# A change to a kernel

A Trainium2 kernel in raw Bass. Each change is traced through the code before it is run; then its result is given, and at the end why.

## The inputs

From the reference program:

~~~python
kernel_name = 'mk_seq_preln_d1_jaxref_r4_7a8758'
~~~

The reference program's inputs, by name, type and shape:

~~~text
L0_attn_x_bld: float32 [2, 2048, 256]
L0_attn_Wq: float32 [256, 16, 64]
L0_attn_Wkv_down: float32 [256, 64]
L0_attn_Wk_up: float32 [64, 16, 64]
L0_attn_Wv_up: float32 [64, 16, 64]
L0_attn_Wout: float32 [16, 64, 256]
L0_ffn_router_W: float32 [2, 256, 6]
L0_ffn_router_b: float32 [2, 6]
L0_ffn_gate_bias: float32 [2, 6]
L0_ffn_exp_Wup: float32 [6, 256, 256]
L0_ffn_exp_bup: float32 [6, 256]
L0_ffn_exp_Wg: float32 [6, 256, 256]
L0_ffn_exp_bg: float32 [6, 256]
L0_ffn_exp_Wdown: float32 [6, 256, 256]
L0_ffn_exp_bdown: float32 [6, 256]
L0_ffn_share_Wup: float32 [256, 512]
L0_ffn_share_bup: float32 [512]
L0_ffn_share_Wg: float32 [256, 256]
L0_ffn_share_bg: float32 [256]
L0_ffn_share_Wdown: float32 [256, 256]
L0_ffn_share_bdown: float32 [256]
L0_ffn_norm_w: float32 [2, 256]
~~~

## The kernel

This version passes the check below. Parts that the changes do not touch are left out, as marked.

~~~python
from contextlib import ExitStack
import numpy as np
import concourse.bass as bass
from concourse import mybir
F32 = mybir.dt.float32
F32R = mybir.dt.float32r
ALU = mybir.AluOpType
ACT = mybir.ActivationFunctionType
AX = mybir.AxisListType
P = 128
B, L, D = 2, 2048, 256
H, HD, LD = 16, 64, 64
E, I = 6, 256
# ... lines 14 to 17 left out
TPB = BLK // P
QB = L // BLK
KT = L // P
PAIRS = H // 2
NBLK = B * QB
# ... lines 23 to 25 left out
DMA = 16
SCORE_STEPS = [(qb, kt) for qb in range(QB) for kt in range(TPB * (qb + 1))]
MAX_STEPS = [(TPB * qb + j, c) for qb in range(QB) for j in range(TPB) for c in range(qb + 1)]
STEPS = len(SCORE_STEPS)
# ... lines 30 to 44 left out
        S = {n: ctx.enter_context(nc.semaphore("w_" + n)) for n in names}
# ... lines 46 to 50 left out
        ps = T["ps"]
# ... lines 52 to 181 left out
        S = {n: ctx.enter_context(nc.semaphore("a_" + n)) for n in names}
# ... lines 183 to 194 left out
        sums = sb("sums", [P, QB, TPB])
# ... lines 196 to 201 left out
        ps, xh, xl, kh, kl, va, vc = (T[k] for k in ("ps", "xt_hi", "xt_lo", "k_hi", "k_lo", "v_hi", "v_lo"))
# ... lines 203 to 287 left out
                def turn(p, more, first=False):
                    for half in range(2):
                        for qb in range(QB):
                            divide(p, half, qb)
                            if half or qb:
                                store(p, half - (qb == 0), (qb - 1) % QB)
                            elif not first:
                                store(p - 1, 1, QB - 1)
                            if more and (half, qb) == (0, 2):
                                stage(p + 2, FIRST_JOBS + NJOBS * p + 8)
# ... lines 298 to 542 left out
                def turn(p, first, last):
                    for s in range(2 * STEPS):
                        if not ON_DVE[s]:
                            make_lo(pool, p, s, first, S["lo_pool"])
                        for n, (_, head, qb) in splits_at(s, last):
                            split_lo(head % 2, qb, FIRST_SPLITS + NSPLITS * p + n,
                                     POOL_LOS * p + los_before(s + 1, False))
# ... lines 550 to 700 left out
        "ps": ctx.enter_context(nc.psum_tensor("ps", [P, 8, BLK], F32)),
# ... lines 702 to 711 left out
        "xt_hi": sb("xt_hi", [P, DT, L], F32R), "xt_lo": sb("xt_lo", [P, DT, L], F32R),
# ... lines 713 to 717 left out
JT = QB * TPB
TILES = (TOP * L - E) // P + E
SLOTS = TILES * P
# ... lines 721 to 726 stand in the diff
# ... lines 727 to 733 left out
                 "counts", "counted", "assign", "slots", "tiles",
# ... lines 735 to 742 left out
        S = {n: ctx.enter_context(nc.semaphore("f_" + n)) for n in names}
        ps, ident = W["ps"], W["ident"]
# ... lines 745 to 751 left out
        xcur, yg, x1t, wk = F["xcur"], F["yg"], F["x1t"], F["wk"]
        staging = xcur[:, 1].rearrange("p q j d -> p (q j d)").rearrange("p (s n) -> p s n", s=2)
        y_raw = yg[:, :].rearrange("p (k n) -> p k n", n=BLK)
        gath = yg[:, :].rearrange("p (k a d) -> p k a d", a=2, d=D)
# ... lines 756 to 762 left out
# ... lines 763 to 769 stand in the diff
# ... lines 770 to 782 left out
        with nc.Block() as block:
            @block.sync
            def _(sp):
# ... lines 786 to 800 left out
                def store_acc(r):
                    sp.wait_ge(S["acc"], 2 * r + 2)
                    sp.dma_start(acc_dram[r], accw[:, :, :]).then_inc(S["acc_stored"], DMA)
# ... lines 804 to 824 left out
                def load_tile(t):
# ... lines 826 to 832 stand in the diff
# ... lines 833 to 835 left out
                def store_tile(t):
                    b, s = t // TILES % 2, t % TILES
                    sp.wait_ge(S["t_out"], t + 1)
                    sp.dma_start(e_slots[b][s * P:(s + 1) * P, :], eo[:, t % 4]).then_inc(S[f"eo_stored{t % 4}"], DMA)
                def load_acc(r):
# ... lines 841 to 847 stand in the diff
                        sp.wait_ge(S["scaled"], TPB * (r - 1))
                    elif r >= 10:
                        sp.wait_ge(S[f"stored{r % 2}"], DMA * TPB * ((r - 10) // 2 + 1))
# ... lines 851 to 856 stand in the diff
                        sp.dma_start(out_v[r - 8][:, j, :], accr[:, r % 2, j, :]).then_inc(S[f"stored{r % 2}"], DMA)
# ... lines 858 to 861 left out
                up, down = stage_parts(1)
# ... lines 863 to 885 left out
                for r in blocks(0):
# ... lines 887 to 896 left out
# ... lines 897 to 910 stand in the diff
# ... lines 911 to 925 left out
# ... lines 926 to 939 stand in the diff
                    sp.wait_ge(S[f"stored{k}"], DMA * TPB * 4)
            @block.tensor
            def _(pe):
                def project(r):
# ... lines 944 to 947 left out
                    for pair in range(PAIRS):
                        pe.wait_ge(S["y_hi"], PAIRS * r + pair + 1)
                        pe.wait_ge(S["y_lo_odd" if pair % 2 else "y_lo_even"], PAIRS // 2 * r + pair // 2 + 1)
                        for j in range(TPB):
                            for n, (a, b) in enumerate(((y_hi, 0), (y_hi, 1), (y_lo, 0))):
                                mm = pe.matmul(ps[:, j // 2, (j % 2) * D:(j % 2 + 1) * D], a[:, pair % 4, j * P:(j + 1) * P],
# ... lines 954 to 965 stand in the diff
                            pe.wait_ge(S["x_norm"], TPB * r + j + 1)
                        else:
                            pe.wait_ge(S["scaled"], TPB * (r - 8) + j + 1)
                        for dt in range(DT):
                            mm = pe.transpose(ps[:, T_BANK + dt, j * P:(j + 1) * P], xcur[:, b, q, j, dt * P:(dt + 1) * P], ident[:, :])
                    mm.then_inc(S["turned"], 1)
                def route(r):
# ... lines 973 to 977 left out
                    for j in range(TPB):
                        terms = [(x, b, dt) for x, b in ((0, 0), (0, 1), (1, 0)) for dt in range(DT)]
                        for n, (x, b, dt) in enumerate(terms):
# ... lines 981 to 989 stand in the diff
                            pe.wait_ge(S["gated"], 4 * r + k - 1)
# ... lines 991 to 1006 left out
                        mm.then_inc(S["up"], 1)
# ... lines 1008 to 1017 stand in the diff
                        pe.wait_ge(S["bias_sum"], r + 2)
                    for m in range(2):
                        pe.wait_ge(S["g_hi"], 2 * r + m + 1)
                        pe.wait_ge(S["g_lo"], 2 * r + m + 1)
                    for j in range(TPB):
                        terms = [(g, b, it) for g, b in ((0, 0), (0, 1), (1, 0)) for it in range(2)]
                        for n, (g, b, it) in enumerate(terms):
                            mm = pe.matmul(ps[:, DOWN_BANK + j // 2, (j % 2) * D:(j % 2 + 1) * D], gg[:, g, it, j * P:(j + 1) * P],
                                           sdn[:, b, it, :], start=n == 0, stop=n == len(terms) - 1)
# ... lines 1027 to 1037 stand in the diff
                    pe.wait_ge(S["small_in"], small_total)
# ... lines 1039 to 1049 left out
                def make_experts(r):
# ... lines 1051 to 1055 left out
                    for k in range(2):
# ... lines 1057 to 1063 left out
                        for it in range(2):
                            mm = pe.matmul(ps[0:E, DOWN_BANK, 0:D], W["exp_up_bias"][:, it, e, :], gate[:, it, :],
                                           start=k == 0 and it == 0, stop=k == 1 and it == 1)
# ... lines 1067 to 1082 stand in the diff
                    if s == 0:
                        pe.wait_ge(S["tiles"], g + 1)
# ... lines 1085 to 1091 stand in the diff
                        mm = pe.transpose(ps[:, TX + t % 2, dt * P:(dt + 1) * P], xg[:, t % 4, dt * P:(dt + 1) * P], ident[:, :])
# ... lines 1093 to 1108 left out
                def turn_gated(t):
                    pe.wait_ge(S["t_g"], t + 1)
                    if t % (2 * TILES) >= 2:
                        pe.wait_ge(S["t_glo"], t - 1)
# ... lines 1113 to 1119 stand in the diff
                def tile_down(t):
                    pe.wait_ge(S["t_ghi"], t + 1)
                    pe.wait_ge(S["t_glo"], t + 1)
# ... lines 1123 to 1137 left out
                def tiles(c):
                    first, end = 2 * TILES * c, 2 * TILES * (c + 1)
                    turn_tile(first)
                    turn_tile(first + 1)
# ... lines 1142 to 1147 stand in the diff
                            turn_gated(t - 1)
# ... lines 1149 to 1165 stand in the diff
                    i = pair // 2
                    act.wait_ge(S[f"y_in{i % 2}"], DMA * (2 * r + i // 2 + 1))
                    if PAIRS * r + pair >= 4:
                        act.wait_ge(S["proj"], PAIRS * r + pair - 3)
# ... lines 1170 to 1175 stand in the diff
                    act.wait_ge(S["up"], 4 * r + k + 1)
                    if r:
                        act.wait_ge(S["g_sum"], 2 * r)
                    act.activation(ss[:, k, :], ps[:, 2 * (k % 2) + 1, :], ACT.Silu,
                                   bias=W["share_b_gate2"][:, k:k + 1]).then_inc(S["silu"], 1)
# ... lines 1181 to 1183 left out
                def g_hi(r):
                    for m in range(2):
                        act.wait_ge(S["g_sum"], 2 * r + m + 1)
                        if r:
                            act.wait_ge(S["down"], 2 * r)
                        act.activation(gg[:, 0, m, :], g0[:, m, :], ACT.Copy).then_inc(S["g_hi"], 1)
# ... lines 1190 to 1216 left out
                def block_of(r):
# ... lines 1218 to 1230 stand in the diff
# ... lines 1231 to 1251 left out
                def tile_out(t):
                    act.wait_ge(S["t_down"], t + 1)
                    if t >= 4:
# ... lines 1255 to 1261 stand in the diff
                        act.wait_ge(S["squared"], u)
                    act.activation(F["junk"][:, :], accr[:, u // 4 % 2, u % 4, :], ACT.Square,
                                   accum_out=F["sums"][:, u // 4 % 2, u % 4:u % 4 + 1]).then_inc(S["squared"], 1)
# ... lines 1265 to 1296 left out
                for r in blocks(1):
                    if 9 <= r < 13:
                        for u in range(16 + 4 * (r - 9), 20 + 4 * (r - 9)):
# ... lines 1300 to 1306 stand in the diff
# ... lines 1307 to 1313 left out
                def g_lo(r):
                    for m in range(2):
                        pool.wait_ge(S["g_hi"], 2 * r + m + 1)
                        pool.tensor_tensor(gg[:, 1, m, :], g0[:, m, :], f32(gg[:, 0, m, :]), ALU.subtract).then_inc(S["g_lo"], 1)
                def scatter(g, n):
                    b, j, k = g % 2, n // 2, n % 2
                    if n == 0:
                        pool.wait_ge(S["slots"], g + 1)
                    if g == 0 and n == 0:
# ... lines 1323 to 1336 stand in the diff
                def rms(r):
                    pool.wait_ge(S["scale_var"], r + 1)
                    if r >= 2:
                        pool.wait_ge(S["scaled"], TPB * (r - 1))
                    pool.tensor_tensor(F["rms"][:, r % 2, :], F["rms_var"][:, :], W["minus_half"][:, :], ALU.pow).then_inc(S["scale"], 1)
                def block_of(r):
# ... lines 1343 to 1346 left out
                    if r + 2 < 8:
# ... lines 1348 to 1358 stand in the diff
                    if g in (0, 2):
                        for k in range((n[q] + n[q + 1]) // 2, n[q + 1]):
                            scatter(g, k)
                    if 8 <= r < 12:
                        for u in range(16 + 4 * (r - 8), 20 + 4 * (r - 8)):
                            gather(u)
                def tiles(c):
# ... lines 1366 to 1376 stand in the diff
                    rms(8 * c + 3)
# ... lines 1378 to 1389 left out
                pool.affine_select(out=W["before"][:, :], in_=W["before"][:, :], compare_op=ALU.is_gt, fill=0.0,
                                   base=0, pattern=[[1, P]], channel_multiplier=-1).then_inc(S["filled"], 1)
# ... lines 1392 to 1399 left out
# ... lines 1400 to 1409 stand in the diff
# ... lines 1410 to 1413 left out
                def residual(r):
                    dve.wait_ge(S[f"x_in{r % 2}"], DMA * (r // 2 + 1))
                    for k in range(2):
                        dve.wait_ge(S["proj"], PAIRS * r + PAIRS)
                        two = x1t[:, r % 2, 2 * k:2 * k + 2, :]
# ... lines 1419 to 1438 left out
                def xt_lo(r):
                    for dt in range(DT):
                        dve.wait_ge(S["xt_hi"], 2 * r + dt + 1)
                        dve.tensor_tensor(xt[:, 1, dt, :], ps[:, T_BANK + dt, :], f32(xt[:, 0, dt, :]), ALU.subtract).then_inc(S["xt_lo"], 1)
# ... lines 1443 to 1460 left out
                    dve.tensor_tensor(eq[:, :, :, :], eq[:, :, :, :], W["earlier"][:, :, :, :], ALU.mult).then_inc(S["route"], 1)
# ... lines 1462 to 1475 left out
                def weigh(r):
                    b, q = part(r)
                    js = slice(TPB * q, TPB * (q + 1))
                    dve.wait_ge(S["tanh"], r + 1)
                    dve.tensor_scalar(F["mix"][:, b, 0, js], F["tanh"][:, :], 0.5, 0.5, ALU.mult, ALU.add).then_inc(S["route"], 1)
# ... lines 1481 to 1533 stand in the diff
                    dve.wait_ge(S["gated"], 4 * r + 3 + m)
# ... lines 1535 to 1545 stand in the diff
                    up, down = stage_parts(1)
                    dve.wait_ge(S["w_hi"], 1)
                    dve.tensor_tensor(sup[:, 1, 0].rearrange("p n t i -> p (n t i)"), up.rearrange("p n t i -> p (n t i)"),
# ... lines 1549 to 1579 left out
                def bias_lo():
                    dve.wait_ge(S["bias_hi"], 1)
                    dve.tensor_tensor(W["bias"][32:32 + E, :], W["exp_biases"][:, :], f32(W["bias"][0:E, :]), ALU.subtract).then_inc(S["bias_lo"], 1)
# ... lines 1583 to 1592 stand in the diff
                    row = accr[:, u // 4 % 2, u % 4, :]
                    dve.wait_ge(S["add_a"], u + 1)
                    dve.scalar_tensor_tensor(out=row, in0=gath[:, u % 4, 1, :], scalar=F["mix"][:, g % 2, 1, j:j + 1], in1=row,
                                             op0=ALU.mult, op1=ALU.add).then_inc(S["add_b"], 1)
                def variance(r):
                    dve.wait_ge(S["squared"], TPB * (r + 1))
                    if r:
                        dve.wait_ge(S["scale"], r)
                    dve.tensor_scalar(F["rms_var"][:, :], F["sums"][:, r % 2, :], 1.0 / D, RMS_EPS, ALU.mult, ALU.add).then_inc(S["scale_var"], 1)
                def normalize(r):
                    b, q = part(r)
                    c = r // 8
                    dve.wait_ge(S["scale"], r + 1)
                    for j in range(TPB):
                        row = accr[:, r % 2, j, :]
                        out = row if c else xcur[:, b, q, j, :]
                        dve.scalar_tensor_tensor(out=out, in0=row, scalar=F["rms"][:, r % 2, j:j + 1], in1=W["norm_w"][:, c, :],
                                                 op0=ALU.mult, op1=ALU.mult).then_inc(S["scaled"], 1)
                    if c:
                        dve.wait_ge(S[f"x1_in{r % 2}"], DMA * ((r - 8) // 2 + 1))
                        for j in range(TPB):
                            row = accr[:, r % 2, j, :]
                            dve.wait_ge(S["scaled"], TPB * r + j + 1)
                            dve.tensor_tensor(row, row, x1t[:, r % 2, j, :], ALU.add).then_inc(S["out_ready"], 1)
                def block_of(r):
# ... lines 1618 to 1627 left out
# ... lines 1628 to 1643 stand in the diff
# ... lines 1644 to 1646 left out
                    if r == 2:
# ... lines 1648 to 1656 stand in the diff
                    dve.wait_ge(S["t_hi"], t + 1)
                    dve.tensor_tensor(tx[:, t % 2, 1].rearrange("p t n -> p (t n)"), ps[:, TX + t % 2, 0:D],
                                      f32(tx[:, t % 2, 0].rearrange("p t n -> p (t n)")), ALU.subtract).then_inc(S["t_lo"], 1)
# ... lines 1660 to 1663 left out
                    dve.tensor_tensor(eg[:, t % 2, :], ps[:, TU + t % 2, 0:I], es[:, t % 2, :], ALU.mult).then_inc(S["t_g"], 1)
# ... lines 1665 to 1668 left out
                def tiles(c):
# ... lines 1670 to 1672 left out
# ... lines 1673 to 1682 stand in the diff
                            add_second(u)
                            if u % 4 == 0 and u % JT:
# ... lines 1685 to 1714 left out
                xt_lo(8)
# ... lines 1716 to 1727 stand in the diff
# ... lines 1728 to 1733 left out
def build_mixture(nc, W, w, y_dram, out):
# ... lines 1735 to 1737 left out
    x1_dram = nc.dram_tensor("x1_kept", [NBLK, P, TPB, D], F32).ap()
    with ExitStack() as ctx:
        def sb(name, shape, dt=F32):
            return ctx.enter_context(nc.sbuf_tensor(name, shape, dt))
        W = dict(W)
# ... lines 1743 to 1752 left out
        W["earlier"] = sb("earlier", [P, TPB, E, E])
        W["before"], W["all"] = sb("before", [P, P]), sb("all", [P, P])
        W["count"], W["steps"], W["own"] = sb("count", [P, TILES]), sb("steps", [P, JT]), sb("own", [P, 1])
        F = {"yy": sb("yy", [P, 2, 4, BLK], F32R), "xt": sb("xt", [P, 2, DT, BLK], F32R), "gg": sb("gg", [P, 2, 2, BLK], F32R),
             "pick": sb("pick", [P, 2, TILES], F32R),
             "xcur": sb("xcur", [P, 2, QB, TPB, D]), "yg": sb("yg", [P, 4 * BLK]), "x1t": sb("x1t", [P, 2, TPB, D]),
# ... lines 1759 to 1761 left out
             "sums": sb("sums_sq", [P, 2, TPB]), "rms": sb("rms", [P, 2, TPB]), "rms_var": sb("rms_var", [P, TPB]),
# ... lines 1763 to 1765 left out
             "first": sb("first", [P, 2, JT, E]), "second": sb("second", [P, 2, JT, E]), "chosen": sb("chosen", [P, 2, JT, E]),
             "mix": sb("mix", [P, 2, 2, JT]), "ranks": sb("ranks", [P, 2, JT * E]),
             "run0": sb("run0", [P, 24, E]), "run1": sb("run1", [P, 24, E]),
             "large": sb("large", [P, E, JT]), "ntile": sb("ntile", [P, E]), "lower": sb("lower", [P, E, E]),
             "base_t": sb("base_t", [P, E]), "base_s": sb("base_s", [P, E]), "place": sb("place", [P, JT, E]),
             "picked": sb("picked", [P, JT, E]), "slot_f": sb("slot_f", [P, 2, JT]), "slot_i": sb("slot_i", [P, 2, 2, JT], I32),
             "over": sb("over", [P, TILES, E - 1]), "tile_f": sb("tile_f", [P, TILES]), "tile_i": sb("tile_i", [P, 2, TILES], I32),
# ... lines 1773 to 1828 left out
~~~

## The check

Each version is built for the chip and then run in the instruction-level simulator with its race detector on. The run must end, and the outputs must be finite and agree with the reference within bounds. A version can fail by a data race, a semaphore race, a deadlock, NaN or inf, wrong values, a read of memory that it has not written, or a refusal by the build. The simulator fills memory that was never written with NaN and refuses most reads of bytes that still belong to an earlier tile. The race detector takes semaphore waits and drains, with what follows from them, as order. Queue order serves between TensorE's matmuls and transposes, except in the row-tile case below; on another engine it does not order a compute instruction's write after an earlier compute instruction's read, whatever the distance. It also counts as data races, when nothing orders them, two engines on one PSUM bank and 32-partition quadrant, reads included; two matmuls from different row tiles of one tiling mode into one bank and quadrant; and two Pool instructions in which different Q7 cores both read or both write the same 16 partitions, the cores being counted from each operand's start partition. A wait on an engine's compute instruction covers its earlier compute instructions. Most reads of SBUF or PSUM bytes last written under another tensor's name are refused, padding included.

## Change 1, to the kernel above

~~~diff
--- before.py
+++ after.py
@@ -721,6 +721,7 @@
 PREP = ["share_up", "share_gate0", "share_gate1", "share_down"] + [f"{k}{e}" for e in range(E) for k in ("up", "gate")] + [
     f"down{e}" for e in range(E)]
 SPLIT = {name: n + 1 for n, name in enumerate(PREP)}
+LATE = (14, 15)
 def build_tokens(nc, W, F, w, x_v, out_v, y_v, x_slots, e_slots, acc_dram, x1_dram):
     with ExitStack() as ctx:
         names = ["small_in", "stage0", "stage1", "filled", "zeroed", "cleared",
@@ -763,7 +764,7 @@
         xt, gg, accw, accr = F["xt"], F["gg"], F["accw"], F["accr"]
         sup, sdn, wu = W["sup"], W["sdn"], W["wu"]
         full = slice(None)
-        T_BANK, DOWN_BANK = 6, 4
+        T_BANK, DOWN_BANK, COUNT_BANK = 6, 4, 2
         TU, TX, TG, TD = 0, 2, 4, 6
         small = ["router_b", "gate_bias", "norm_w", "exp_biases", "exp_up_bias", "share_b_down", "share_b_up", "share_b_gate"]
         small_total = DMA * (len(small) + ROUNDS)
@@ -826,7 +827,7 @@
                     if t % TILES == 0:
                         sp.wait_ge(S[f"scattered{t // TILES}"], DMA * 2 * JT)
                     if t % (2 * TILES) == 0:
-                        last = 8 * (t // (2 * TILES)) + 8
+                        last = LATE[0] if t else 8
                         sp.wait_ge(S["gated"], 4 * last)
                         sp.wait_ge(S["g_sum"], 2 * last)
                     if t >= 4:
@@ -841,7 +842,7 @@
                     if r == 0:
                         sp.wait_ge(S["acc_stored"], DMA * 8)
                     elif r == 8:
-                        sp.wait_ge(S["acc_stored"], DMA * 16)
+                        sp.wait_ge(S["acc_stored"], DMA * LATE[0])
                         sp.wait_ge(S["x1_stored0"], DMA * 4)
                         sp.wait_ge(S["x1_stored1"], DMA * 4)
                     if 2 <= r < 10:
@@ -851,6 +852,9 @@
                     sp.dma_start(accr[:, r % 2], acc_dram[r]).then_inc(S[f"acc_in{r % 2}"], DMA)
                     if r >= 8:
                         sp.dma_start(x1t[:, r % 2], x1_dram[r - 8]).then_inc(S[f"x1_in{r % 2}"], DMA)
+                def load_x1(r):
+                    sp.wait_ge(S[f"stored{r % 2}"], DMA * TPB * ((r - 10) // 2 + 1))
+                    sp.dma_start(x1t[:, r % 2], x1_dram[r - 8]).then_inc(S[f"x1_in{r % 2}"], DMA)
                 def store_out(r):
                     for j in range(TPB):
                         sp.wait_ge(S["out_ready"], TPB * (r - 8) + j + 1)
@@ -897,14 +901,17 @@
                     if r in (0, 1):
                         load_expert(2 * r + 2)
                         load_expert(2 * r + 3)
+                    if r:
+                        store_acc(r - 1)
                     if r == 6:
                         for e in range(E):
                             load_down(e)
-                    store_acc(r)
                 def tiles(c):
                     first = 2 * TILES * c
                     for t in range(first, first + 3):
                         load_tile(t)
+                    if c == 0:
+                        store_acc(7)
                     for t in range(first, first + 2 * TILES):
                         if t + 3 < first + 2 * TILES:
                             load_tile(t + 3)
@@ -926,14 +933,15 @@
                 for r in blocks(1):
                     if r < 12:
                         load_acc(r - 4)
-                    store_acc(r)
+                    if r - 1 in range(8, 14):
+                        store_acc(r - 1)
                 tiles(1)
                 load_acc(12)
                 load_acc(13)
                 store_out(12)
-                load_acc(14)
+                load_x1(14)
                 store_out(13)
-                load_acc(15)
+                load_x1(15)
                 store_out(14)
                 store_out(15)
                 for k in range(2):
@@ -954,12 +962,14 @@
                                                nn[:, b, pair, :], start=pair == 0 and n == 0 and j % 2 == 0,
                                                stop=pair == PAIRS - 1 and n == 2, skip_group_check=True)
                         mm.then_inc(S["proj"], 1)
-                def turn(r):
+                def turn(r, n):
                     if r == 8:
                         pe.wait_ge(S["t_out"], 2 * TILES)
-                    elif r:
-                        pe.wait_ge(S["logits"], r)
-                        pe.wait_ge(S["xt_lo"], 2 * r)
+                    elif n == 16:
+                        pe.wait_ge(S["t_out"], 4 * TILES)
+                    elif n:
+                        pe.wait_ge(S["logits"], min(n, 16))
+                        pe.wait_ge(S["xt_lo"], 2 * n)
                     b, q = part(r)
                     for j in range(TPB):
                         if r < 8:
@@ -981,9 +991,18 @@
                             mm = pe.matmul(ps[:, T_BANK, j * 8:j * 8 + E], xt[:, x, dt, j * P:(j + 1) * P],
                                            W["router"][:, b, c, dt, :], start=n == 0, stop=n == len(terms) - 1)
                     mm.then_inc(S["routed"], 1)
-                def shared_up(r):
-                    for k in range(4):
+                def shared_up(r, ks):
+                    for k in ks:
                         n, m = k // 2, k % 2
+                        if r in LATE and k == 0:
+                            pe.wait_ge(S["xt_hi"], 2 * r + 6)
+                            pe.wait_ge(S["xt_lo"], 2 * r + 6)
+                        if r == LATE[0] and k == 0:
+                            pe.wait_ge(S["t_g"], 4 * TILES)
+                        if r == LATE[0] and k == 1:
+                            pe.wait_ge(S["t_lo"], 4 * TILES)
+                        if k == 1 and r and r % QB == 0:
+                            pe.wait_ge(S["counted"], r // QB)
                         if k >= 2:
                             pe.wait_ge(S["gated"], 4 * r + k - 1)
                         elif r:
@@ -1008,10 +1027,10 @@
                 def shared_down(r):
                     if r == 8:
                         pe.wait_ge(S["t_glo"], 2 * TILES)
+                    elif r == LATE[0]:
+                        pe.wait_ge(S["t_glo"], 4 * TILES)
                     elif r:
                         pe.wait_ge(S["acc"], 2 * r)
-                    if r % QB == QB - 1:
-                        pe.wait_ge(S["counted"], r // QB + 1)
                     if r == 0:
                         pe.wait_ge(S["share_bias"], 1)
                     if r < 3:
@@ -1027,11 +1046,11 @@
                         if j % 2:
                             mm.then_inc(S["down"], 1)
                 def count(g):
-                    pe.wait_ge(S["acc"], 2 * (QB * g + QB - 1))
+                    pe.wait_ge(S["gated"], 4 * min(QB * g + QB, LATE[0]))
                     pe.wait_ge(S["route"], ROUTE_STEPS * (QB * g + QB - 1) + 9)
                     mask = F["chosen"][:, g % 2].rearrange("p j e -> p (j e)")
-                    pe.matmul(ps[:, DOWN_BANK, 0:JT * E], W["before"][:, :], mask, start=True, stop=True)
-                    pe.matmul(ps[:, DOWN_BANK, JT * E:2 * JT * E], W["all"][:, :], mask, start=True, stop=True).then_inc(S["counts"], 1)
+                    pe.matmul(ps[:, COUNT_BANK, 0:JT * E], W["before"][:, :], mask, start=True, stop=True)
+                    pe.matmul(ps[:, COUNT_BANK, JT * E:2 * JT * E], W["all"][:, :], mask, start=True, stop=True).then_inc(S["counts"], 1)
                 def make_shared():
                     up_t, gate = stage_parts(0)
                     pe.wait_ge(S["stage0"], 2 * DMA)
@@ -1067,16 +1086,22 @@
                         mm.then_inc(S["made"], 1)
                 def block_of(r):
                     route(r)
-                    shared_up(r)
+                    if r not in LATE:
+                        shared_up(r, range(3))
+                    if r == LATE[0]:
+                        shared_down(r - 1)
                     if (r + 1) % 8:
-                        turn(r + 1)
+                        turn(r + 1, r + 1)
+                    if r not in LATE:
+                        shared_up(r, (3,))
+                        if r % 8:
+                            shared_down(r - 1)
                     if r + 2 < 8:
                         project(r + 2)
                     if r < 3:
                         make_experts(r)
                     if r % QB == QB - 1:
                         count(r // QB)
-                    shared_down(r)
                 expert = {}
                 def turn_tile(t):
                     g, s = t // TILES, t % TILES
@@ -1085,7 +1110,9 @@
                     if t >= 2:
                         pe.wait_ge(S["t_lo"], t - 1)
                     if t == 2 * TILES:
-                        pe.wait_ge(S["gated"], 4 * 16)
+                        pe.wait_ge(S["gated"], 4 * LATE[0])
+                    if t % (2 * TILES) == 0:
+                        pe.wait_ge(S["counted"], t // TILES + 2)
                     expert[t] = pe.value_load(F["tile_i"][0:1, g % 2, s:s + 1], min_val=0, max_val=E - 1)
                     pe.wait_ge(S[f"xg_in{t % 4}"], DMA * (t // 4 + 1))
                     for dt in range(DT):
@@ -1113,7 +1140,7 @@
                     elif t < 2:
                         pe.wait_ge(S["acc"], 2 * 8)
                     else:
-                        pe.wait_ge(S["acc"], 2 * 16)
+                        pe.wait_ge(S["acc"], 2 * LATE[0])
                     for it in range(2):
                         mm = pe.transpose(ps[:, TG + t % 2, it * P:(it + 1) * P], eg[:, t % 2, it * P:(it + 1) * P], ident[:, :])
                     mm.then_inc(S["t_turned"], 1)
@@ -1142,6 +1169,8 @@
                     for t in range(first, end + 2):
                         if t < end:
                             tile_up(t)
+                        if t == 0:
+                            shared_down(7)
                         if t - 2 >= first:
                             tile_down(t - 2)
                         if first <= t - 1 < end:
@@ -1149,17 +1178,25 @@
                         if t + 2 < end:
                             turn_tile(t + 2)
                 project(0)
-                turn(0)
+                turn(0, 0)
                 make_shared()
                 project(1)
                 for r in blocks(0):
                     block_of(r)
                 pe.wait_ge(S["bias_lo"], 1)
                 tiles(0)
-                turn(8)
+                turn(8, 8)
                 for r in blocks(1):
                     block_of(r)
                 tiles(1)
+                turn(14, 16)
+                shared_up(14, range(3))
+                turn(15, 17)
+                shared_up(14, (3,))
+                shared_up(15, (0, 1))
+                shared_down(14)
+                shared_up(15, (2, 3))
+                shared_down(15)
             @block.scalar
             def _(act):
                 def split_y(r, pair):
@@ -1170,6 +1207,12 @@
                     act.activation(y_hi[:, pair % 4, :], y_raw[:, pair % 4, :], ACT.Copy).then_inc(S["y_hi"], 1)
                 def xt_hi(r):
                     act.wait_ge(S["turned"], r + 1)
+                    if r == 17:
+                        act.wait_ge(S["up"], 4 * 15)
+                    elif r < 15:
+                        act.wait_ge(S["up"], 4 * r)
+                    else:
+                        act.wait_ge(S["routed"], r)
                     for dt in range(DT):
                         act.activation(xt[:, 0, dt, :], ps[:, T_BANK + dt, :], ACT.Copy).then_inc(S["xt_hi"], 1)
                 def silu(r, k):
@@ -1218,13 +1261,16 @@
                     if r + 2 < 8:
                         for pair in range(4):
                             split_y(r + 2, pair)
-                    silu(r, 0)
+                    if r not in LATE:
+                        silu(r, 0)
                     tanh(r)
-                    for k in range(1, 4):
-                        silu(r, k)
-                    g_hi(r)
+                    if r not in LATE:
+                        for k in range(1, 4):
+                            silu(r, k)
                     if (r + 1) % 8:
                         xt_hi(r + 1)
+                    if r not in LATE:
+                        g_hi(r)
                     if r + 2 < 8:
                         for pair in range(4, PAIRS):
                             split_y(r + 2, pair)
@@ -1255,7 +1301,10 @@
                         act.wait_ge(S[f"eo_stored{t % 4}"], DMA * (t // 4))
                     act.activation(eo[:, t % 4, :], ps[:, TD + t % 2, 0:D], ACT.Copy).then_inc(S["t_out"], 1)
                 def square(u):
-                    act.wait_ge(S["add_b"], u + 1)
+                    if u // TPB in LATE:
+                        act.wait_ge(S["acc"], u // 2 + 1)
+                    else:
+                        act.wait_ge(S["add_b"], u + 1)
                     if u >= 8:
                         act.wait_ge(S["scale_var"], u // TPB - 1)
                     if u:
@@ -1300,7 +1349,21 @@
                             square(u)
                     block_of(r)
                 tiles(1)
-                for u in range(48, 64):
+                xt_hi(16)
+                silu(14, 0)
+                silu(14, 1)
+                silu(14, 2)
+                silu(14, 3)
+                xt_hi(17)
+                g_hi(14)
+                for u in range(48, 52):
+                    square(u)
+                silu(15, 0)
+                silu(15, 1)
+                silu(15, 2)
+                silu(15, 3)
+                g_hi(15)
+                for u in range(52, 64):
                     square(u)
             @block.gpsimd
             def _(pool):
@@ -1323,14 +1386,14 @@
                         pool.wait_ge(S["cleared"], 2 * DMA)
                     pool.indirect_dma_start(out=x_slots[b], out_offset=bass.IndirectOffsetOnAxis(F["slot_i"][:, b, k, j:j + 1], axis=0),
                                             in_=xcur[:, b, j // TPB, j % TPB, :], in_offset=None).then_inc(S[f"scattered{g}"], DMA)
-                def gather(u):
+                def gather(u, ks=(0, 1)):
                     g, j = u // JT, u % JT
-                    if j == 0:
+                    if j == 0 and 0 in ks:
                         for k in range(4):
                             pool.wait_ge(S[f"eo_stored{k}"], DMA * len([t for t in range(TILES * (g + 1)) if t % 4 == k]))
                     if u >= 4:
                         pool.wait_ge(S["add_b"], u - 3)
-                    for k in range(2):
+                    for k in ks:
                         pool.indirect_dma_start(out=gath[:, u % 4, k, :], out_offset=None, in_=e_slots[g % 2],
                                                 in_offset=bass.IndirectOffsetOnAxis(F["slot_i"][:, g % 2, k, j:j + 1], axis=0)
                                                 ).then_inc(S[f"gathered{u % 4}"], DMA)
@@ -1348,11 +1411,12 @@
                         y_lo_odd(r + 2, 1)
                         y_lo_odd(r + 2, 3)
                     g, q = r // QB - 1, r % QB
-                    n = [0, 8, 20, 32, 32]
+                    n = [0, 8, 20, 32, 32] if r < 8 else [0, 14, 26, 32, 32]
                     if g in (0, 2):
                         for k in range(n[q], (n[q] + n[q + 1]) // 2):
                             scatter(g, k)
-                    g_lo(r)
+                    if r not in LATE:
+                        g_lo(r)
                     if r + 2 < 8:
                         y_lo_odd(r + 2, 5)
                         y_lo_odd(r + 2, 7)
@@ -1366,11 +1430,14 @@
                     first = 2 * TILES * c
                     for t in range(first, first + 2 * TILES):
                         i = t - first
-                        if 2 <= i < 34:
-                            scatter(2 * c + 1, i - 2)
-                        k = i - TILES
-                        if k >= 2 and k % 2 == 0 and (k - 2) // 2 < JT:
-                            gather(32 * c + (k - 2) // 2)
+                        for n in range(2 * JT):
+                            if 5 + n - n // 6 == i:
+                                pool.wait_ge(S["t_up"], t)
+                                scatter(2 * c + 1, n)
+                        k = i - TILES - 2
+                        if 0 <= k < 2 * JT:
+                            pool.wait_ge(S["t_up"], t)
+                            gather(32 * c + k // 2, (k % 2,))
                         r = norm_at(t + 1, c)
                         if r is not None:
                             rms(r)
@@ -1400,10 +1467,21 @@
                 for r in blocks(1):
                     block_of(r)
                 tiles(1)
-                for u in range(48, 64):
+                for u in range(48, 52):
                     gather(u)
-                    if u % 4 == 3 and u >= 55:
-                        rms(u // 4 - 1)
+                g_lo(14)
+                for u in range(52, 54):
+                    gather(u)
+                rms(12)
+                for u in range(54, 58):
+                    gather(u)
+                rms(13)
+                for u in range(58, 60):
+                    gather(u)
+                g_lo(15)
+                for u in range(60, 64):
+                    gather(u)
+                rms(14)
                 rms(15)
             @block.vector
             def _(dve):
@@ -1481,53 +1559,59 @@
                     dve.tensor_scalar(F["mix"][:, b, 1, js], F["tanh"][:, :], -0.5, 0.5, ALU.mult, ALU.add).then_inc(S["route"], 1)
                 def take_counts(g):
                     dve.wait_ge(S["counts"], g + 1)
-                    dve.tensor_copy(F["ranks"][:, :, :].rearrange("p a n -> p (a n)"), ps[:, DOWN_BANK, 0:2 * JT * E]).then_inc(S["counted"], 1)
-                def assign(g):
-                    b = g % 2
-                    base = ASSIGN_STEPS * g
-                    def done(ins, n):
-                        ins.then_inc(S["assign"], 1)
-                        dve.wait_ge(S["assign"], base + n)
+                    dve.tensor_copy(F["ranks"][:, :, :].rearrange("p a n -> p (a n)"), ps[:, COUNT_BANK, 0:2 * JT * E]).then_inc(S["counted"], 1)
+                def assigned(g, n, ins):
+                    ins.then_inc(S["assign"], 1)
+                    dve.wait_ge(S["assign"], ASSIGN_STEPS * g + n)
+                def total_before(g):
                     runs = [F["run0"], F["run1"]]
-                    local = F["ranks"][:, 0, :].rearrange("p (j e) -> p j e", e=E)
                     total = F["ranks"][:, 1, :].rearrange("p (j e) -> p j e", e=E)
                     dve.wait_ge(S["counted"], g + 1)
-                    done(dve.tensor_copy(runs[0][:, 8:24, :], total), 1)
+                    assigned(g, 1, dve.tensor_copy(runs[0][:, 8:24, :], total))
                     for n, k in enumerate((1, 2, 4, 8)):
                         old, new = runs[n % 2], runs[(n + 1) % 2]
-                        done(dve.tensor_tensor(new[:, 8:24, :], old[:, 8:24, :], old[:, 8 - k:24 - k, :], ALU.add), 2 + n)
-                    sums = runs[0]
-                    large, ntile, base_t = F["large"], F["ntile"], F["base_t"]
-                    done(dve.tensor_scalar(W["steps"][:, 0:JT], W["count"][:, 0:JT], float(P), None, ALU.mult), 6)
-                    done(dve.tensor_tensor(large[:, :, :], sums[:, 23, :, None].broadcast_to([P, E, JT]),
-                                           W["steps"][:, None, 0:JT].broadcast_to([P, E, JT]), ALU.is_gt), 7)
-                    done(dve.tensor_reduce(ntile[:, :], large[:, :, :], AX.X, ALU.add), 8)
-                    done(dve.tensor_tensor(F["lower"][:, :, :], W["earlier"][:, 0, :, :], ntile[:, None, :].broadcast_to([P, E, E]), ALU.mult), 9)
-                    done(dve.tensor_reduce(base_t[:, :], F["lower"][:, :, :], AX.X, ALU.add), 10)
+                        assigned(g, 2 + n, dve.tensor_tensor(new[:, 8:24, :], old[:, 8:24, :], old[:, 8 - k:24 - k, :], ALU.add))
+                def first_tiles(g):
+                    large, ntile = F["large"], F["ntile"]
+                    assigned(g, 6, dve.tensor_scalar(W["steps"][:, 0:JT], W["count"][:, 0:JT], float(P), None, ALU.mult))
+                    assigned(g, 7, dve.tensor_tensor(large[:, :, :], F["run0"][:, 23, :, None].broadcast_to([P, E, JT]),
+                                                     W["steps"][:, None, 0:JT].broadcast_to([P, E, JT]), ALU.is_gt))
+                    assigned(g, 8, dve.tensor_reduce(ntile[:, :], large[:, :, :], AX.X, ALU.add))
+                    assigned(g, 9, dve.tensor_tensor(F["lower"][:, :, :], W["earlier"][:, 0, :, :],
+                                                     ntile[:, None, :].broadcast_to([P, E, E]), ALU.mult))
+                    assigned(g, 10, dve.tensor_reduce(F["base_t"][:, :], F["lower"][:, :, :], AX.X, ALU.add))
+                def places(g):
                     place = F["place"]
-                    done(dve.tensor_tensor(place[:, :, :], sums[:, 8:24, :], total, ALU.subtract), 11)
-                    done(dve.tensor_tensor(place[:, :, :], place[:, :, :], local, ALU.add), 12)
-                    done(dve.tensor_scalar(F["base_s"][:, :], base_t[:, :], float(P), None, ALU.mult), 13)
-                    done(dve.tensor_tensor(place[:, :, :], place[:, :, :], F["base_s"][:, None, :].broadcast_to([P, JT, E]), ALU.add), 14)
+                    local, total = (F["ranks"][:, a, :].rearrange("p (j e) -> p j e", e=E) for a in range(2))
+                    assigned(g, 11, dve.tensor_tensor(place[:, :, :], F["run0"][:, 8:24, :], total, ALU.subtract))
+                    assigned(g, 12, dve.tensor_tensor(place[:, :, :], place[:, :, :], local, ALU.add))
+                    assigned(g, 13, dve.tensor_scalar(F["base_s"][:, :], F["base_t"][:, :], float(P), None, ALU.mult))
+                    assigned(g, 14, dve.tensor_tensor(place[:, :, :], place[:, :, :],
+                                                      F["base_s"][:, None, :].broadcast_to([P, JT, E]), ALU.add))
+                def slots(g):
+                    b = g % 2
                     for k, mask in enumerate((F["first"], F["second"])):
-                        done(dve.tensor_tensor(F["picked"][:, :, :], place[:, :, :], mask[:, b], ALU.mult), 15 + 2 * k)
-                        done(dve.tensor_reduce(F["slot_f"][:, k, :], F["picked"][:, :, :], AX.X, ALU.add), 16 + 2 * k)
+                        assigned(g, 15 + 2 * k, dve.tensor_tensor(F["picked"][:, :, :], F["place"][:, :, :], mask[:, b], ALU.mult))
+                        assigned(g, 16 + 2 * k, dve.tensor_reduce(F["slot_f"][:, k, :], F["picked"][:, :, :], AX.X, ALU.add))
                     if g >= 2:
                         dve.wait_ge(S["scaled"], JT * (g - 1))
                     dve.tensor_copy(F["slot_i"][:, b], F["slot_f"][:, :, :]).then_inc(S["slots"], 1)
-                    done(dve.tensor_tensor(F["over"][:, :, :], W["count"][:, 0:TILES, None].broadcast_to([P, TILES, E - 1]),
-                                           base_t[:, None, 1:E].broadcast_to([P, TILES, E - 1]), ALU.is_ge), 19)
-                    done(dve.tensor_reduce(F["tile_f"][:, :], F["over"][:, :, :], AX.X, ALU.add), 20)
-                    done(dve.tensor_copy(F["tile_i"][:, b, :], F["tile_f"][:, :]), 21)
+                def tile_experts(g):
+                    b = g % 2
+                    assigned(g, 19, dve.tensor_tensor(F["over"][:, :, :], W["count"][:, 0:TILES, None].broadcast_to([P, TILES, E - 1]),
+                                                      F["base_t"][:, None, 1:E].broadcast_to([P, TILES, E - 1]), ALU.is_ge))
+                    assigned(g, 20, dve.tensor_reduce(F["tile_f"][:, :], F["over"][:, :, :], AX.X, ALU.add))
+                    assigned(g, 21, dve.tensor_copy(F["tile_i"][:, b, :], F["tile_f"][:, :]))
                     dve.tensor_scalar(F["pick"][:, b, :], F["tile_f"][:, :], W["own"][:, :], None, ALU.is_equal).then_inc(S["tiles"], 1)
                 def gated(r, k):
                     dve.wait_ge(S["silu"], 4 * r + k + 1)
                     out = g0[:, k, :] if k < 2 else ss[:, k, :]
                     if k < 2 and r:
                         dve.wait_ge(S["g_lo"], 2 * r - 1 + k)
-                    if k == 0 and r == 8:
+                    if k == 0 and r in (8, LATE[0]):
+                        done = 2 * TILES if r == 8 else 4 * TILES
                         for i in range(4):
-                            dve.wait_ge(S[f"eo_stored{i}"], DMA * len([t for t in range(2 * TILES) if t % 4 == i]))
+                            dve.wait_ge(S[f"eo_stored{i}"], DMA * len([t for t in range(done) if t % 4 == i]))
                     dve.scalar_tensor_tensor(out=out, in0=ps[:, 2 * (k % 2), :], scalar=W["share_b_up2"][:, k:k + 1], in1=ss[:, k, :],
                                              op0=ALU.add, op1=ALU.mult).then_inc(S["gated"], 1)
                 def add_gated(r, m):
@@ -1535,11 +1619,17 @@
                     dve.tensor_tensor(g0[:, m, :], g0[:, m, :], ss[:, 2 + m, :], ALU.add).then_inc(S["g_sum"], 1)
                 def take_shared(r):
                     b, q = part(r)
-                    if r:
+                    if r in LATE:
+                        dve.wait_ge(S["add_b"], TPB * (r + 1))
+                    elif r:
                         dve.wait_ge(S["acc_stored"], DMA * r)
                     for k in range(2):
                         dve.wait_ge(S["down"], 2 * r + k + 1)
                         js = slice(2 * k, 2 * k + 2)
+                        if r in LATE:
+                            two = accr[:, r % 2, js, :]
+                            dve.tensor_tensor(two, ps[:, DOWN_BANK + k, :].rearrange("p (j d) -> p j d", d=D), two, ALU.add).then_inc(S["acc"], 1)
+                            continue
                         dve.tensor_tensor(accw[:, js, :], ps[:, DOWN_BANK + k, :].rearrange("p (j d) -> p j d", d=D),
                                           xcur[:, b, q, js, :], ALU.add).then_inc(S["acc"], 1)
                 def split_shared():
@@ -1583,10 +1673,14 @@
                 def add_first(u):
                     g, j = u // JT, u % JT
                     row = accr[:, u // 4 % 2, u % 4, :]
-                    if u % 4 == 0:
+                    late = u // TPB in LATE
+                    if late and u % 4 == 0:
+                        dve.wait_ge(S[f"stored{u // 4 % 2}"], DMA * TPB * (u // 8 - 4))
+                    elif u % 4 == 0:
                         dve.wait_ge(S[f"acc_in{u // 4 % 2}"], DMA * (u // 8 + 1))
+                    base = xcur[:, 1, j // TPB, j % TPB, :] if late else row
                     dve.wait_ge(S[f"gathered{u % 4}"], 2 * DMA * (u // 4 + 1))
-                    dve.scalar_tensor_tensor(out=row, in0=gath[:, u % 4, 0, :], scalar=F["mix"][:, g % 2, 0, j:j + 1], in1=row,
+                    dve.scalar_tensor_tensor(out=row, in0=gath[:, u % 4, 0, :], scalar=F["mix"][:, g % 2, 0, j:j + 1], in1=base,
                                              op0=ALU.mult, op1=ALU.add).then_inc(S["add_a"], 1)
                 def add_second(u):
                     g, j = u // JT, u % JT
@@ -1628,16 +1722,21 @@
                     if r + 2 < 8:
                         y_lo_even(r + 2, 0)
                         y_lo_even(r + 2, 2)
-                    gated(r, 0)
+                    if r not in LATE:
+                        gated(r, 0)
                     weigh(r)
                     if 9 <= r < 13:
                         normalize(r - 5)
-                    for k in range(1, 4):
-                        gated(r, k)
-                    for m in range(2):
-                        add_gated(r, m)
+                    if r not in LATE:
+                        for k in range(1, 4):
+                            gated(r, k)
                     if (r + 1) % 8:
                         xt_lo(r + 1)
+                    if 1 <= r % 8 and r - 1 not in LATE:
+                        take_shared(r - 1)
+                    if r not in LATE:
+                        for m in range(2):
+                            add_gated(r, m)
                     if r + 2 < 8:
                         y_lo_even(r + 2, 4)
                         y_lo_even(r + 2, 6)
@@ -1648,9 +1747,12 @@
                         bias_lo()
                     if r % QB == QB - 1:
                         take_counts(r // QB)
-                    take_shared(r)
-                    if r % QB == QB - 1:
-                        assign(r // QB)
+                    if r % 8 == QB - 1:
+                        total_before(r // QB)
+                        first_tiles(r // QB)
+                        places(r // QB)
+                        slots(r // QB)
+                        tile_experts(r // QB)
                     if r == 6:
                         split_down()
                 def tile_lo(t):
@@ -1673,10 +1775,22 @@
                     for t in range(first, end + 1):
                         if t < end:
                             tile_gated(t)
+                        if t == 0:
+                            take_shared(7)
                         if first <= t - 1:
                             tile_glo(t - 1)
                         if t + 2 < end:
                             tile_lo(t + 2)
+                        if t == first:
+                            total_before(2 * c + 1)
+                        if t == first + 1:
+                            first_tiles(2 * c + 1)
+                        if t == first + 2:
+                            places(2 * c + 1)
+                        if t == first + 3:
+                            slots(2 * c + 1)
+                        if t == first + 4:
+                            tile_experts(2 * c + 1)
                         u = unit_at(t, c)
                         if u is not None:
                             add_first(u)
@@ -1716,12 +1830,43 @@
                 for r in blocks(1):
                     block_of(r)
                 tiles(1)
-                for r in range(12, 16):
-                    for u in range(4 * r, 4 * r + 4):
-                        add_first(u)
-                        add_second(u)
-                    variance(r)
-                    normalize(r)
+                xt_lo(16)
+                for k in range(4):
+                    gated(14, k)
+                xt_lo(17)
+                for m in range(2):
+                    add_gated(14, m)
+                for u in range(48, 52):
+                    add_first(u)
+                    add_second(u)
+                gated(15, 0)
+                gated(15, 1)
+                variance(12)
+                gated(15, 2)
+                gated(15, 3)
+                for m in range(2):
+                    add_gated(15, m)
+                for u in range(52, 56):
+                    add_first(u)
+                    add_second(u)
+                normalize(12)
+                variance(13)
+                for u in range(56, 58):
+                    add_first(u)
+                    add_second(u)
+                normalize(13)
+                for u in range(58, 60):
+                    add_first(u)
+                    add_second(u)
+                take_shared(14)
+                variance(14)
+                for u in range(60, 64):
+                    add_first(u)
+                    add_second(u)
+                take_shared(15)
+                normalize(14)
+                variance(15)
+                normalize(15)
         clear_semaphores(nc, S.values())
 FILLS = 6 + TILES + 2
 ROUTE_STEPS, ASSIGN_STEPS = 13, 21
~~~

### Trace

1. Hunks in order.
- Header: `LATE = (14, 15)`, `COUNT_BANK = 2`.
- SP: the first tile load of phase 1 and `load_acc(8)` use 14 as their limit. `store_acc` runs one block late and stops at 13. `load_x1` loads x1t only.
- PE: `turn(r, n)` is split from its count. `shared_up` takes a list of k. `shared_down(r-1)` moves into the next block. `count` moves to bank 2. Blocks 14 and 15 do up and down after `tiles(1)`.
- ACT: `xt_hi` gains waits on `up` or `routed`. `g_hi` follows `xt_hi`. Late `square` waits on `acc`.
- Pool: gathers are split by k, scatters are moved, and the tail is new.
- DVE: `assign` is cut into five parts. `take_shared` moves, and its late form adds PSUM into accr. `add_first` uses xcur as late base. The tail is new.

2. Does the store of accw keep pace? `store_acc(r-1)` runs in SP blocks 1 to 7, giving 0..6. Then `tiles(0)` stores 7, and blocks 9..14 store 8..13, which makes 14 stores. `load_acc(8)` waits `DMA * LATE[0]`, also 14. DVE `take_shared(r)` waits `acc_stored` r; for 7 that needs `store_acc(6)`, placed in SP block 7. `store_acc(7)` follows three tile loads, which need `gated` 32 and `g_sum` 16, both from DVE block 7. No cycle.

3. Is xt overwritten while it is read? `xt_hi(r)` for r < 15 waits `up` 4r, so `shared_up(r-1)` is complete. `xt_hi(15)` and `xt_hi(16)` wait `routed` 15 and 16, and xt has no shared_up reader there. `xt_hi(17)` waits `up` 60, all four of block 14. `xt_lo` writes behind `xt_hi`'s semaphore. `shared_up(14)` waits 2*14+6 = 34, which is 17 turns of two. `shared_up(15)` waits 36.

4. T_BANK is banks 6 and 7, as is TD. `turn(14, 16)` waits `t_out` 4*TILES. `turn(15, 17)` waits `logits` min(17, 16) and `xt_lo` 34, so both readers of turn 16 are finished.

5. Bank 2 now holds the counts. `count(g)` waits `gated` 16, 32, 48, 56 for g = 0..3; the last is min(16, 14)*4. The next writer after g=0 is `shared_up(4, k=1)`, which waits `counted` 1. After g=1 it is `turn_tile(0)`, which waits `counted` 0+2 = 2; `shared_up(8, k=1)` asks 2 again, `shared_up(12, k=1)` asks 3. After g=3, `turn_tile(2*TILES)` waits 2+2 = 4. Every writer is held.

6. The removed `counted` wait in `shared_down` also ordered the tiles after the logits reads. `turn_tile` now waits `counted` 2 or 4 on DVE, which covers its earlier reads of banks 6 and 7. Banks 0 to 3 before `tiles(0)`: `count(1)` waits `gated` 32. The read of bank 3 by silu precedes the matching `gated`.

7. Banks 4 and 5: in `tiles(0)` PE does `tile_up(0)`, then `shared_down(7)`, and `turn_gated(0)` only at t=1 with `acc` 16. DVE gives that in `take_shared(7)` at t=0, after `tile_gated(0)`, which needs only `tile_up(0)`. Phase 1 waits `acc` 28, from block 14's `shared_down(13)`. `shared_down(14)` waits `t_glo` 4*TILES, and `shared_down(15)` waits `acc` 30. `make_experts(r)` also writes bank 4 after `shared_down(r-1)`; its waits are in left-out lines.

8. Does the delayed down lock g0 and gg? `g_hi(r)` waits `down` 2r, incremented by PE block r's `shared_down(r-1)`. That needs `g_hi(r-1)` and `g_lo(r-1)` of the previous block. DVE takes `take_shared(r-1)` and then `add_gated(r)`, which frees `g_hi(r)`. `g_lo(r)` follows. `gated(r+1, 0)` waits `g_lo` 2r+1. The chain is acyclic.

9. Tile buffers overlapping ss, g0, xt or gg are named in left-out lines. What shows: loads wait `g_sum` 28, eo is written only after `tile_down`, itself after `shared_down(7)` or `(13)`, and `gated(14, 0)` waits every `eo_stored`. Whether tx shares gg with the delayed `shared_down(7)` cannot be read.

10. TILES is (4096-6)//128+6 = 37 if TOP is 2. Scatters: 5+n-n//6 gives i=5 for n=0, i=10 for n=5 and n=6, i=31 for n=31, so all 32 go before tile 37. `slots` comes at i=3 and `tile_experts` at i=4. Slots of g=3 need `scaled` 32, reached by `normalize(7)` in block 12. Block scatters with [0,14,26,32,32] cover 0..31 once.

11. Gathers: k runs 0..31 at i = 39..70, two per unit, so `2 * DMA` per unit still arrives. The new wait `t_up` t asks for the previous tile's up only; DVE at i=39+2j has already passed `tile_gated` there, so unit u cannot starve even at that iteration. `unit_at` and `norm_at` are left out, so the spacing of `rms` against the second gather is unseen.

12. The assign parts: `run0`, `base_t` and `ranks` live across DVE tile work. `take_counts(2)` at block 11 is the next writer of ranks, long after places(1), each step with its own `assign` wait. Masks of b=1 are rewritten only from block 12. Step numbers 1..21 remain complete.

13. The tail, run by hand. DVE: `xt_lo(16)`, gated(14,0..3), with PE doing up(14,0..2), turn 17, up(14,3). ACT passes silu(14,3), `xt_hi(17)`, then `g_hi(14)` once `add_gated(14)` gives `g_sum` 30. Pool's gathers 48..51 need `add_b` up to 48, from the tiles. `g_lo(14)` follows, so gated(15,0) has its `g_lo` 29. silu(15,0) follows squares 48..51, whose adds DVE has done.
variance(12) needs `squared` 52: done. up(15,2) follows down(14), which has `g_lo(14)`. rms(12) needs `scale_var` 13, then gathers 54..57 need `add_b` up to 54. DVE's adds 52, 53 come first, so 56 and 57 flow.
`variance(13)` needs squares 52..55, behind `g_hi(15)`, which waits `down` 30 from down(14). Fine.

14. Late accumulators: `add_first(56)` waits `stored0` 12*DMA, stores 8, 10, 12; normalize(12) precedes it on DVE. `add_first(60)` waits `stored1` 12*DMA, and normalize(13) precedes. Base is xcur[1, 2] and xcur[1, 3], which are blocks 14 and 15. `take_shared(14)` waits `add_b` 60 and adds the down product, so the sum is the old one reordered. square(56) and square(57) wait `acc` 29, square(58) 30, square(60) 31.

15. Last part: variance(14) needs `scale` 14, given by rms(13) before gather 58. Gather 60 follows `g_lo(15)`, whose `g_hi(15)` was free. rms(14) waits `scale_var` 15 and `scaled` 52; rms(15) waits 56. x1: loads 8, 10, 12 give three on parity 0, `load_x1(14)` the fourth, as normalize(14) requires. The final `stored` of 16*DMA is met on each parity.

16. Operand rules: late `take_shared` has one PSUM input and an SBUF input, legal since the Trainium skill's PSUM page forbids only two PSUM tensor inputs. No tile is added.

17. Weighing: nothing printed fails. The riskiest new access is `take_shared` writing accr in place between adds and squares, closed by `dve.wait_ge(S["add_b"], TPB * (r + 1))` and `act.wait_ge(S["acc"], u // 2 + 1)`. Residual doubt lies in unseen overlaps of tile buffers and in `norm_at`. The forecast is a pass.

Verdict before the run: it passes the check (chance of passing: 77 in 100).

### Result

The version passed the check. It also gave the right result on a Trainium2 chip.

## Why change 1 passed

A near version failed with a data race:

~~~text
RaceCondition: Single-core race (core 0)
WRITE(work) without proper synchronization with prior op READ(work) that updates f_eo_stored0 to 592, but this WRITE only waited on f_eo_stored0 >= 576. The prior op is SDMA packets on HWDGE queue of SP (qSPDynamicHW) engines 0,1,2,3,4,5,6,7,8,9,10,11,12,13,14,15 (#979 on engine 0).
Prior Instruction I-12851 :  SP DMACopy wait:S[f_t_out]>=145 out=[dt.float32@e_slots1_set+1081344:[[256, 128], [1, 256]]] in=[dt.float32@work_set+2048:[[3072, 128], [1, 256]]] queue=qSPDynamicHW mode=Copy oob_is_err=True cce_op=AluOpType.bypass single_packet=False ant_dge_precooked=True  update:S[f_eo_stored0]+=16
[cut]
~~~

From that version to this one:

~~~diff
--- before.py
+++ after.py
@@ -1356,15 +1356,13 @@
                 silu(14, 3)
                 xt_hi(17)
+                g_hi(14)
                 for u in range(48, 52):
                     square(u)
                 silu(15, 0)
                 silu(15, 1)
-                g_hi(14)
-                for u in range(52, 56):
-                    square(u)
                 silu(15, 2)
                 silu(15, 3)
                 g_hi(15)
-                for u in range(56, 64):
+                for u in range(52, 64):
                     square(u)
             @block.gpsimd
@@ -1470,8 +1468,10 @@
                     block_of(r)
                 tiles(1)
-                for u in range(48, 54):
+                for u in range(48, 52):
+                    gather(u)
+                g_lo(14)
+                for u in range(52, 54):
                     gather(u)
                 rms(12)
-                g_lo(14)
                 for u in range(54, 58):
                     gather(u)
@@ -1609,7 +1609,8 @@
                     if k < 2 and r:
                         dve.wait_ge(S["g_lo"], 2 * r - 1 + k)
-                    if k == 0 and r == 8:
+                    if k == 0 and r in (8, LATE[0]):
+                        done = 2 * TILES if r == 8 else 4 * TILES
                         for i in range(4):
-                            dve.wait_ge(S[f"eo_stored{i}"], DMA * len([t for t in range(2 * TILES) if t % 4 == i]))
+                            dve.wait_ge(S[f"eo_stored{i}"], DMA * len([t for t in range(done) if t % 4 == i]))
                     dve.scalar_tensor_tensor(out=out, in0=ps[:, 2 * (k % 2), :], scalar=W["share_b_up2"][:, k:k + 1], in1=ss[:, k, :],
                                              op0=ALU.add, op1=ALU.mult).then_inc(S["gated"], 1)
~~~

The fragile place is the reuse of `work` once `tiles(1)` ends. Tiles leave through `eo`; SP still reads those bytes for `e_slots` when block 14's shared expert starts writing.

In the near version `gated` waited for the stores only at `r == 8`. The message shows the SP read of `work` at `work_set+2048`, behind `wait:S[f_t_out]>=145`, so t = 144; its completion takes `f_eo_stored0` to 592 (37 × 16). The racing write had waited for 576 only. That is 36 × 16, what `tile_out(144)` asks for with `DMA * (t // 4)`. The write is not named: likely `gated(14, ...)` or `silu(14, ...)`, as the layout of `work` is left out.

This version uses `r in (8, LATE[0])` with `done = 4 * TILES`. Of 148 tiles each residue has 37, so `gated(14, 0)` waits for 592 on all four. Later writes inherit it: `shared_up(14, k=2)` waits for `gated` 57, and `silu(14, 2)` waits for that matmul.

The deciding rule is in the message, and the Trainium skill's DMA page agrees: a wait for less than the full completion count does not order a later access. `t_out` only says that `eo` was filled. Before the change, the tail had no shared-expert work after `tiles(1)`.

The trace in hindsight. The forecast was right. Step 9 decided it: it records that "`gated(14, 0)` waits every `eo_stored`", but it does not form the count 592 or follow the wait on to `silu(14, 2)`. Step 17 names `take_shared` on `accr` as the riskiest access, while the near version broke on `work`. Step 9 on tile buffers, step 7 on `make_experts` and step 11 on `unit_at` and `norm_at` rest on left-out lines; the passing run found no fault there. The message confirms step 10's TILES = 37, since t = 144 gives s = 33 and 33 × 128 × 256 = 1081344.

To carry over. When compute moves past a tile phase whose output buffers it reuses, check that its first write to each of those buffers is ordered by a full DMA count after the last store from it, and that writes to them on other engines follow from that wait.
